# A change to a kernel

A Trainium2 kernel in raw Bass. Each change is traced through the code before it is run; then its result is given, and at the end why.

## The inputs

The reference program's inputs, by name, type and shape:

~~~text
x: float32 [2, 256, 512]
ctx_4096: float32 [2, 512, 512]
g_xattn: float32 [2]
g_ffn: float32 [2]
L0_xattn_Wq: float32 [512, 4096]
L0_xattn_Wk: float32 [512, 1024]
L0_xattn_Wv: float32 [512, 1024]
L0_xattn_Wo: float32 [4096, 512]
L0_xattn_q_norm_w: float32 [128]
L0_xattn_k_norm_w: float32 [128]
L0_ffn_gate_w: float32 [512, 8]
L0_ffn_up_w: float32 [512, 1024]
L0_ffn_down_w: float32 [1024, 512]
L0_ffn_fc1_w: float32 [512, 256]
L0_ffn_fc2_w: float32 [256, 512]
L0_ffn_expert_w: float32 [256, 256]
L0_ffn_ln_gamma: float32 [512]
L0_ffn_ln_beta: float32 [512]
L1_xattn_Wq: float32 [512, 512]
L1_xattn_Wk: float32 [512, 128]
L1_xattn_Wv: float32 [512, 128]
L1_xattn_Wo: float32 [512, 512]
L1_ffn_w_gate: float32 [256, 512]
L1_ffn_s_wgate: float32 [256]
L1_ffn_w_up: float32 [256, 512]
L1_ffn_s_wup: float32 [256]
L1_ffn_w_down: float32 [512, 256]
L1_ffn_s_wdown: float32 [512]
L1_ffn_inv_gate: float32 [512]
L1_ffn_inv_up: float32 [512]
L1_ffn_inv_inter: float32 [256]
~~~

## The kernel

This version passes the check below. Parts that the changes do not touch are left out, as marked.

~~~python
from contextlib import ExitStack
import concourse.bass as bass
from concourse import mybir
fp32 = mybir.dt.float32
f32r = mybir.dt.float32r
bf16 = mybir.dt.bfloat16
ALU = mybir.AluOpType
ACT = mybir.ActivationFunctionType
AX = mybir.AxisListType
P = 128
B, SQ, SC, HID = 2, 256, 512, 512
ROWS = B * SQ
# ... lines 13 to 15 left out
GRP = HEADS // KVH
SKV = SC + SQ
KVT = SKV // P
NKT = B * KVT
LATENT_TILES = [b * KVT + SC // P + i for b in range(B) for i in range(SQ // P)]
CTX_TILES = [b * KVT + i for b in range(B) for i in range(SC // P)]
D1 = HID // HEADS
INT0, LAT, NE = 1024, 256, 8
INT1 = 256
KV1 = KVH * D1
RMS_EPS, LN_EPS, QMAX = 1e-6, 1e-5, 127.0
ROUND = 12582912.0
def f32(ap):
    return ap.bitcast(fp32)
# ... lines 30 to 37 left out
def rsqrt_rows(pool, out, var, add, half, step, base=0):
    pool.tensor_scalar(out, var, add, None, ALU.add).then_inc(step, 1)
    pool.wait_ge(step, base + 1)
    pool.tensor_tensor(out, out, half, ALU.pow).then_inc(step, 1)
# ... lines 42 to 45 left out
def prep(nc, S, ctx, A):
    sb, sem = S.sb_in(ctx), S.sem_in(ctx)
    stage = sb("ctx_stage", [P, KT, B * SC], fp32)
# ... lines 49 to 51 left out
    half = sb("p_half", [P, RT], fp32)
    bank = [S.psum_in(ctx)(f"p_bank{i}", [P, 512], fp32) for i in range(2)]
# ... lines 54 to 57 left out
    with nc.Block() as block:
        @block.sync
        def _(sp):
            sp.dma_start(S.X[:], A.x.rearrange("b (t p) d -> p (b t) d", p=P)).then_inc(x_in, 16)
            S.load_wq(sp, 0)
            for b in range(B):
                sp.dma_start(stage[:, :, b * SC:(b + 1) * SC],
# ... lines 65 to 67 left out
        def _(pool):
# ... lines 69 to 77 left out
            zero = S.zero[:].unsqueeze(1).to_broadcast([P, KT, GRP * D0])
# ... lines 79 to 82 left out
        def _(act):
# ... lines 84 to 87 left out
            for t, tile in enumerate(LATENT_TILES):
                act.wait_ge(tr_done, t + 1)
                act.activation(S.kvH[:, :, tile * P:(tile + 1) * P],
                               bank[t % 2][:].rearrange("p (k n) -> p k n", k=KT), ACT.Copy).then_inc(hi_done, 1)
            for i, tile in enumerate(CTX_TILES):
                act.wait_ge(ctx_in[i // (SC // P)], 16)
# ... lines 94 to 98 left out
        def _(dve):
            dve.wait_ge(x_in, 16)
            layernorm_stats(dve, S.X, stats, mv, stats_done)
            dve.wait_ge(rstd_step, 2)
            for t in range(RT):
                dve.tensor_scalar(xn[:, t, :], S.X[:, t, :], mv[:, t, 0:1], rstd[:, t:t + 1],
                                  ALU.subtract, ALU.mult).then_inc(xn_done, 1)
            for t, tile in enumerate(LATENT_TILES):
                dve.wait_ge(hi_done, t + 1)
                dve.tensor_tensor(S.kvL[:, :, tile * P:(tile + 1) * P],
                                  bank[t % 2][:].rearrange("p (k n) -> p k n", k=KT),
                                  f32(S.kvH[:, :, tile * P:(tile + 1) * P]), ALU.subtract).then_inc(lo_done, 1)
            for i, tile in enumerate(CTX_TILES):
# ... lines 112 to 119 left out
        def _(pe):
            pe.wait_ge(const_done, 4)
            for t in range(RT):
# ... lines 123 to 125 left out
                for k in range(KT):
                    last = pe.transpose(bank[t % 2][:, k * P:(k + 1) * P], xn[:, t, k * P:(k + 1) * P], S.ident[:])
                last.then_inc(tr_done, 1)
def attn0(nc, S, ctx, A):
    sb, sem = S.sb_in(ctx), S.sem_in(ctx)
# ... lines 131 to 146 left out
    negmax, rsum = sb("negmax", [P, 16], fp32), sb("rsum", [P, 16], fp32)
    ps = S.psum_in(ctx)
    score = [ps(f"score{i}", [P, 1024], fp32) for i in range(2)]
    tbank = [ps(f"tbank{i}", [P, 512], fp32) for i in range(2)]
    obank = [ps(f"obank{i}", [P, 512], fp32) for i in range(2)]
    pbank = [score[i // 2][:, (i % 2) * 512:(i % 2 + 1) * 512] for i in range(4)]
    U, CH = 2 * GRP, 3
    order = [("q", 0), ("k", 0), ("k", 1), ("k", 2)]
    for u in range(U):
        if u % 2 == 0 and u // 2 + 1 < GRP:
            order.append(("q", u // 2 + 1))
        if u % 2 == 1 and u >= 3:
            order.append(("r", (u - 3) // 2))
        order += [("p", CH * u + j) for j in range(CH)]
    order.append(("r", GRP - 1))
    at = {name: i for i, name in enumerate(order)}
    TC = len(order)
# ... lines 164 to 170 left out
    pe_s, s_max, s_exp, r_inv = sem("pe_s"), sem("s_max"), sem("s_exp"), sem("r_inv")
# ... lines 172 to 178 left out
    with nc.Block() as block:
# ... lines 180 to 195 left out
        def _(pool):
            def split(hi, lo, stage, arrived, g, done):
                pool.wait_ge(arrived, 16 * g + 16)
                zero = S.zero[:].unsqueeze(1).to_broadcast(list(stage.shape))
# ... lines 200 to 240 left out
        def _(act):
# ... lines 242 to 274 left out
            def exp(g, m):
                act.wait_ge(s_max, 16 * g + m + 1)
                if m >= NP:
                    act.wait_ge(pe_t, TC * g + at["p", CH * (m // 2 - 1) - 1] + 1)
                act.activation(probs[:, m % NP, :], score[m % 2][:, 0:SKV], ACT.Exp, bias=negmax[:, m:m + 1],
                               accum_out=rsum[:, m:m + 1]).then_inc(s_exp, 1)
# ... lines 281 to 323 left out
        def _(dve):
# ... lines 325 to 328 left out
            def sum_squares(g, it):
# ... lines 330 to 332 left out
                dve.tensor_reduce(ss[:, a:a + n], sq[:, it % 3, 0:n], AX.X, ALU.add).then_inc(ss_done, 1)
# ... lines 334 to 336 left out
            def normalise(g, it):
                (rows, n), a = item(it), GRP * it
                dve.wait_ge(rn_done, NIT * g + it + 1)
                dve.tensor_tensor(rows, rows, rn[:, a:a + n].unsqueeze(2).to_broadcast([P, n, D0]),
# ... lines 341 to 345 left out
            def fill_items(g, first):
                for it in range(first, NIT):
# ... lines 348 to 365 left out
            def maximum(g, m):
                dve.wait_ge(pe_s, 16 * g + m + 1)
                dve.tensor_reduce(negmax[:, m:m + 1], score[m % 2][:, 0:SKV], AX.X, ALU.max,
                                  negate=True).then_inc(s_max, 1)
            def reciprocals(g, h):
                dve.wait_ge(s_exp, 16 * g + 4 * h + 4)
# ... lines 372 to 392 left out
            def add_out(g, t):
                dve.wait_ge(pe_wo, RT * g + t + 1)
                dve.scalar_tensor_tensor(S.X[:, t, :], obank[t % 2][:], S.tanh_g[:, 0:1], S.X[:, t, :],
# ... lines 396 to 424 left out
        def _(pe):
            def project_q(g, t):
                if t == 0:
                    pe.wait_ge(wq_split, NS * g + NS)
                cols = slice(LATENT_TILES[t] * P, (LATENT_TILES[t] + 1) * P)
# ... lines 430 to 433 left out
            def project_kv(g):
                pe.wait_ge(wkv_split, NS * g + NS)
                for c in range(NKV):
# ... lines 437 to 440 left out
                    for j in range(2):
                        cols = slice((2 * c + j) * P, (2 * c + j + 1) * P)
# ... lines 443 to 447 left out
            def transposes(g, name, ins):
# ... lines 449 to 451 left out
                for n, block_in in enumerate(ins):
# ... lines 453 to 461 left out
            def transpose_factors(g, h):
                pe.wait_ge(r_inv, GRP * g + h + 1)
                transposes(g, ("r", h), [rsum[:, 4 * h + n:4 * h + n + 1].to_broadcast([P, P]) for n in range(4)])
            def scores(g, u):
# ... lines 466 to 470 left out
                for m in (2 * u, 2 * u + 1):
                    if u:
                        pe.wait_ge(s_exp, 16 * g + m - 1)
                    q = slice(b * SQ + (m % 2) * P, b * SQ + (m % 2 + 1) * P)
                    for k0, n in ((0, 512), (512, 256)):
                        keys = slice(b * SKV + k0, b * SKV + k0 + n)
                        i = mm3(pe, score[m % 2][:, k0:k0 + n], (qTH[:, h, q], qTL[:, h, q]),
                                (kTH[:, keys], kTL[:, keys]), True, True)
                    i.then_inc(pe_s, 1)
            def transpose_probs(g, u, j):
                if j == 0:
                    pe.wait_ge(s_exp, 16 * g + 2 * u + 2)
                transposes(g, ("p", CH * u + j),
                           [probs[:, (2 * u + qt) % NP, (2 * j + kt) * P:(2 * j + kt + 1) * P]
                            for kt in range(2) for qt in range(2)])
            def times_v(g, u, j):
# ... lines 487 to 490 left out
                for kt in range(2):
                    key = b * KVT + 2 * j + kt
                    part = slice(kt * 256, (kt + 1) * 256)
                    i = mm3(pe, obank[h % 2][:, b * SQ:(b + 1) * SQ], (vH[:, key, :], vL[:, key, :]),
                            (ptH[:, c % NPT, part], ptL[:, c % NPT, part]), j == 0 and kt == 0, j == CH - 1 and kt == 1)
# ... lines 496 to 512 left out
            def output(g, t):
# ... lines 514 to 518 left out
                rows = slice(t * P, (t + 1) * P)
                for h in range(GRP):
                    i = mm3(pe, obank[t % 2][:], (oTH[:, h, rows], oTL[:, h, rows]),
# ... lines 522 to 550 left out
def ffn0(nc, S, ctx, A):
    sb, sem, ps = S.sb_in(ctx), S.sem_in(ctx), S.psum_in(ctx)
    NI, NL = INT0 // P, LAT // P
    upH, upL = sb("upH", [P, KT, INT0], f32r), sb("upL", [P, KT, INT0], f32r)
    downH, downL = sb("downH", [P, NI, HID], f32r), sb("downL", [P, NI, HID], f32r)
    fcH, fcL = sb("fcH", [P, KT * LAT], f32r), sb("fcL", [P, KT * LAT], f32r)
    (fc1H, fc1L), (fc2H, fc2L) = (tuple(w[:].rearrange("p (t n) -> p t n", n=n) for w in (fcH, fcL))
                                  for n in (LAT, HID))
    expertH, expertL = sb("expertH", [P, NL, LAT], f32r), sb("expertL", [P, NL, LAT], f32r)
    gateH, gateL = sb("gateH", [P, KT, NE], f32r), sb("gateL", [P, KT, NE], f32r)
    gamma, beta = sb("gamma", [P, HID], fp32), sb("beta", [P, HID], fp32)
    xnTH, xnTL = sb("f_xnTH", [P, KT, ROWS], f32r), sb("f_xnTL", [P, KT, ROWS], f32r)
    y = sb("f_y", [P, RT, HID], fp32)
    xn, relu = y, y
    (hTH, latTH, expTH), (hTL, latTL, expTL) = (
        (m[:, 0:NI * ROWS].rearrange("p (t n) -> p t n", n=ROWS),
         m[:, NI * ROWS:(NI + NL) * ROWS].rearrange("p (t n) -> p t n", n=ROWS),
         m[:, (NI + NL) * ROWS:(NI + 2 * NL) * ROWS].rearrange("p (t n) -> p t n", n=ROWS))
        for m in (kv[:].rearrange("p k n -> p (k n)") for kv in (S.kvH, S.kvL)))
    logits, top, route = sb("f_logits", [P, RT, NE], fp32), sb("f_top", [P, RT, 8], fp32), sb("f_route", [P, RT], fp32)
    stats, mv, rstd = sb("f_stats", [P, RT, 6], fp32), sb("f_mv", [P, RT, 2], fp32), sb("f_rstd", [P, RT], fp32)
    stats2, mv2, rstd2 = sb("f_stats2", [P, RT, 6], fp32), sb("f_mv2", [P, RT, 2], fp32), sb("f_rstd2", [P, RT], fp32)
# ... lines 573 to 579 stand in the diff
    logitsT, logitsT_done, pe_logits = sb("f_logitsT", [NE, ROWS], fp32), sem("logitsT_done"), sem("pe_logits")
    gate_stage = sb("gate_stage", [P, KT, NE], fp32)
    CHUNK = 1024
    wqo_flat, wkv_flat = (w[:].rearrange("p t n -> p (t n)") for w in (S.wqo_stage, S.wkv_stage))
    slots = [wqo_flat[:, 0:CHUNK], wqo_flat[:, CHUNK:2 * CHUNK], wkv_flat[:, 0:CHUNK]]
    quarters = [slice(i * INT0 // 4, (i + 1) * INT0 // 4) for i in range(4)]
    tiles = [slice(i * NI // 4, (i + 1) * NI // 4) for i in range(4)]
    chunks = ([("fc1", A.fc1_w, fc1H, fc1L)]
              + [(f"up{i}", A.up_w[:, quarters[i]], upH[:, :, quarters[i]], upL[:, :, quarters[i]]) for i in range(2)]
              + [("expert", A.expert_w, expertH[:], expertL[:])]
              + [(f"up{i}", A.up_w[:, quarters[i]], upH[:, :, quarters[i]], upL[:, :, quarters[i]]) for i in range(2, 4)]
              + [(f"down{i}", A.down_w[quarters[i], :], downH[:, tiles[i], :], downL[:, tiles[i], :]) for i in range(4)]
              + [("fc2", A.fc2_w, fc2H, fc2L)])
    ready = {c[0]: 2 * i + 2 for i, c in enumerate(chunks)}
    def staged(c):
        t, n = chunks[c][2].shape[1:]
        return slots[c % 3][:, 0:t * n].rearrange("p (t n) -> p t n", t=t)
    stats_done, rstd_step, xn_done, tr_done, xnT_done = sem("f_stats_done"), sem("f_rstd_step"), sem("f_xn_done"), sem("f_tr_done"), sem("f_xnT_done")
    xnT_lo, lat_lo, exp_lo = sem("f_xnT_lo"), sem("lat_lo"), sem("exp_lo")
    pe_up, relu_done, h_done, h_hi, h_lo = sem("pe_up"), sem("relu_done"), sem("h_done"), sem("h_hi"), sem("h_lo")
    pe_gate, logits_done, top_done, route_done = sem("pe_gate"), sem("logits_done"), sem("top_done"), sem("route_done")
    pe_lat, lat_done, pe_exp, exp_done = sem("pe_lat"), sem("lat_done"), sem("pe_exp"), sem("exp_done")
    pe_down, y_copied, pe_fc2, y_done = sem("pe_down"), sem("y_copied"), sem("pe_fc2"), sem("y_done")
    stats2_done, rstd2_step, affine_step = sem("stats2_done"), sem("rstd2_step"), sem("affine_step")
    with nc.Block() as block:
        @block.sync
        def _(sp):
            def load(c):
                if c >= 3:
                    sp.wait_ge(w_split, 2 * (c - 2))
                sp.dma_start(staged(c), chunks[c][1].rearrange("(t p) n -> p t n", p=P)).then_inc(slot_in[c % 3], 16)
            sp.dma_start(gate_stage[:], A.gate_w.rearrange("(t p) n -> p t n", p=P)).then_inc(w_in["gate"], 16)
            for c in range(3):
                load(c)
            sp.dma_start(gamma[:], A.ln_gamma.partition_broadcast(P)).then_inc(w_in["affine"], 16)
            sp.dma_start(beta[:], A.ln_beta.partition_broadcast(P)).then_inc(w_in["affine"], 16)
            for c in range(3, 5):
                load(c)
            for b in range(B):
                sp.wait_ge(k_lo, b + 1)
# ... lines 620 to 626 stand in the diff
                load(c)
            sp.wait_ge(w_split, 2 * len(chunks))
            sp.dma_start(S.wqo_stage[:], A.wq1.rearrange("(t p) n -> p t n", p=P)).then_inc(S.wq1_in, 16)
        @block.gpsimd
        def _(pool):
            def split(stage, hi, lo, done, base):
                zero = S.zero[:].unsqueeze(1).to_broadcast(list(lo.shape))
# ... lines 634 to 641 stand in the diff
            split(gate_stage[:], gateH[:], gateL[:], gate_split, 0)
            for c, (name, _, hi, lo) in enumerate(chunks):
                if name == "fc2":
                    pool.wait_ge(pe_lat, NL)
                pool.wait_ge(slot_in[c % 3], 16 * (c // 3 + 1))
                split(staged(c), hi, lo, w_split, 2 * c)
            for t in range(RT):
                for var, out, done, step in ((mv2, rstd2, stats2_done, rstd2_step),
                                             (S.mv1, S.rstd1, stats3_done, S.rstd1_step)):
                    pool.wait_ge(done, 2 * t + 2)
                    rsqrt_rows(pool, out[:, t:t + 1], var[:, t, 1:2], LN_EPS, S.neg_half[:, 0:1], step, 2 * t)
        @block.vector
        def _(dve):
            layernorm_stats(dve, S.X, stats, mv, stats_done)
            dve.wait_ge(rstd_step, 2)
            for t in range(RT):
                dve.tensor_scalar(xn[:, t, :], S.X[:, t, :], mv[:, t, 0:1], rstd[:, t:t + 1],
                                  ALU.subtract, ALU.mult).then_inc(xn_done, 1)
            for b in range(B):
                dve.wait_ge(k_hi, b + 1)
                dve.tensor_tensor(S.part[b][:, 1, :], bank[4 + b][:], f32(S.part[b][:, 0, :]),
                                  ALU.subtract).then_inc(k_lo, 1)
            for t in range(RT):
                dve.wait_ge(xnT_done, t + 1)
                dve.tensor_tensor(xnTL[:, :, t * P:(t + 1) * P], bank[t % 2][:].rearrange("p (k n) -> p k n", k=KT),
                                  f32(xnTH[:, :, t * P:(t + 1) * P]), ALU.subtract).then_inc(xnT_lo, 1)
            for i in range(NL):
                dve.wait_ge(lat_done, i + 1)
                dve.tensor_tensor(latTL[:, i, :], bank[i][:], f32(latTH[:, i, :]), ALU.subtract).then_inc(lat_lo, 1)
# ... lines 671 to 678 left out
            for i in range(NI):
# ... lines 680 to 683 left out
                if i == 1:
                    for e in range(NL):
                        dve.wait_ge(exp_done, e + 1)
                        dve.tensor_tensor(expTL[:, e, :], bank[6 + e][:], f32(expTH[:, e, :]), ALU.subtract).then_inc(exp_lo, 1)
# ... lines 688 to 694 left out
            for t in range(RT):
                dve.wait_ge(pe_fc2, t + 1)
                dve.wait_ge(y_copied, t + 1)
                dve.scalar_tensor_tensor(y[:, t, :], bank[4 + t][:], route[:, t:t + 1], y[:, t, :],
# ... lines 699 to 709 left out
                dve.scalar_tensor_tensor(S.X[:, t, :], y[:, t, :], S.tanh_g[:, 2:3], S.X[:, t, :],
                                         ALU.mult, ALU.add).then_inc(affine_step, 1)
                dve.wait_ge(affine_step, 3 * t + 3)
                tile_stats(S.X[:, t, :], stats[:, t, :], S.mv1[:, t, :], stats3_done, 2 * t)
        @block.scalar
        def _(act):
            for b in range(B):
                act.wait_ge(pe_k, b + 1)
                act.activation(S.part[b][:, 0, :], bank[4 + b][:], ACT.Copy).then_inc(k_hi, 1)
            for c in range(2):
                act.wait_ge(pe_v, c + 1)
                act.activation(S.v_rows[:, 4 * c:4 * c + 4, :], bank[6 + c][:].rearrange("p (t n) -> p t n", t=4),
                               ACT.Copy).then_inc(v_done, 1)
            for t in range(RT):
                act.wait_ge(tr_done, t + 1)
                act.activation(xnTH[:, :, t * P:(t + 1) * P], bank[t % 2][:].rearrange("p (k n) -> p k n", k=KT),
                               ACT.Copy).then_inc(xnT_done, 1)
            act.wait_ge(pe_gate, 1)
            act.activation(logitsT[:], bank[2][0:NE, :], ACT.Copy).then_inc(logitsT_done, 1)
            for i in range(NL):
                act.wait_ge(pe_lat, i + 1)
                act.activation(latTH[:, i, :], bank[i][:], ACT.Copy).then_inc(lat_done, 1)
            act.wait_ge(pe_logits, 1)
            act.activation(logits[:].rearrange("p t n -> p (t n)"), bank[3][:, 0:RT * NE], ACT.Copy).then_inc(logits_done, 1)
# ... lines 734 to 736 left out
            for i in range(NI):
# ... lines 738 to 740 left out
                act.activation(relu[:, i % RT, :], bank[4 + i % 2][:], ACT.Relu).then_inc(relu_done, 1)
                if i:
                    h_hi_part(i - 1)
                if i == 1:
                    for e in range(NL):
                        act.wait_ge(pe_exp, e + 1)
                        act.activation(expTH[:, e, :], bank[6 + e][:], ACT.Copy).then_inc(exp_done, 1)
            h_hi_part(NI - 1)
            for t in range(RT):
# ... lines 750 to 752 left out
                act.activation(y[:, t, :], bank[t][:], ACT.Copy).then_inc(y_copied, 1)
        @block.tensor
        def _(pe):
            pe.wait_ge(S.wkv1_split, 2)
            for b in range(B):
                cols = slice(b * SKV, b * SKV + SC)
                for k in range(KT):
                    i = mm3(pe, bank[4 + b][:], (S.wkvH[:, k, 0:KV1], S.wkvL[:, k, 0:KV1]),
                            (S.kvH[:, k, cols], S.kvL[:, k, cols]), k == 0, k == KT - 1)
                i.then_inc(pe_k, 1)
            for c in range(2):
                for j in range(4):
                    tile = CTX_TILES[4 * c + j]
                    cols = slice(tile * P, (tile + 1) * P)
                    for k in range(KT):
                        i = mm3(pe, bank[6 + c][:, j * KV1:(j + 1) * KV1], (S.kvH[:, k, cols], S.kvL[:, k, cols]),
                                (S.wkvH[:, k, KV1:2 * KV1], S.wkvL[:, k, KV1:2 * KV1]), k == 0, k == KT - 1)
                i.then_inc(pe_v, 1)
            for t in range(RT):
# ... lines 772 to 774 left out
                for k in range(KT):
                    i = pe.transpose(bank[t % 2][:, k * P:(k + 1) * P], xn[:, t, k * P:(k + 1) * P], S.ident[:])
# ... lines 777 to 779 left out
            for k in range(KT):
                i = mm3(pe, bank[2][0:NE, :], (gateH[:, k, :], gateL[:, k, :]), (xnTH[:, k, :], xnTL[:, k, :]),
# ... lines 782 to 784 left out
            def from_xn(out, wH, wL, j):
                cols = slice(j * P, (j + 1) * P)
# ... lines 787 to 789 left out
            for j in range(NL):
                from_xn(bank[j][:], fc1H, fc1L, j).then_inc(pe_lat, 1)
            pe.wait_ge(logitsT_done, 1)
            for t in range(RT):
                i = pe.transpose(bank[3][:, t * NE:(t + 1) * NE], logitsT[:, t * P:(t + 1) * P], S.ident[0:NE, 0:NE])
            i.then_inc(pe_logits, 1)
            pe.wait_ge(k_lo, B)
            def up_tile(j):
# ... lines 798 to 801 left out
                from_xn(bank[4 + j % 2][:], upH, upL, j).then_inc(pe_up, 1)
# ... lines 803 to 807 left out
            for j in range(NL):
                cols = slice(j * P, (j + 1) * P)
                for k in range(NL):
                    i = mm3(pe, bank[6 + j][:], (expertH[:, k, cols], expertL[:, k, cols]),
# ... lines 812 to 818 left out
            for t in range(RT):
                rows = slice(t * P, (t + 1) * P)
                for k in range(NI):
# ... lines 822 to 825 left out
                    i = mm3(pe, bank[t][:], (hTH[:, k, rows], hTL[:, k, rows]), (downH[:, k, :], downL[:, k, :]),
# ... lines 827 to 830 left out
                for k in range(NL):
                    i = mm3(pe, bank[4 + t][:], (expTH[:, k, rows], expTL[:, k, rows]), (fc2H[:, k, :], fc2L[:, k, :]),
                            k == 0, k == NL - 1)
                i.then_inc(pe_fc2, 1)
class Ffn1:
    def __init__(self, nc, S, ctx, A, free):
        sb, sem = S.sb_in(ctx), S.sem_in(ctx)
        self.S, self.A, self.free = S, A, free
# ... lines 839 to 860 left out
        S = self.S
        return ([(S.wqo_stage[:, k, :], self.wguH[:, k, :], self.wguL[:, k, :]) for k in range(KT)]
                + [(self.wdn_stage[:, k, :], self.wdnH[:, k, :], self.wdnL[:, k, :]) for k in range(INT1 // P)])
    def loads(self, sp):
        A, S = self.A, self.S
        for half, src in enumerate((A.w_gateT, A.w_upT)):
            sp.dma_start(S.wqo_stage[:, :, half * INT1:(half + 1) * INT1],
# ... lines 868 to 880 left out
    def sync(self, sp):
        for t in range(RT):
            sp.wait_ge(self.out_ready, t + 1)
            sp.dma_start(self.A.out.rearrange("b (t p) d -> p (b t) d", p=P)[:, t, :],
                         self.S.X[:, t, :]).then_inc(self.stored, 16)
# ... lines 886 to 892 left out
    def vector(self, dve, add_out, x_add):
        S, free = self.S, self.free
        q, gate, up = free.q, free.gate, free.up
        def statistics(t):
            add_out(t)
            dve.wait_ge(x_add, t + 1)
            dve.bn_stats(self.stats[:, t, :], S.X[:, t, :]).then_inc(self.stats_done, 1)
            dve.wait_ge(self.stats_done, 2 * t + 1)
            dve.bn_aggr(self.mv[:, t, :], self.stats[:, t, :]).then_inc(self.stats_done, 1)
        def layernorm(t):
            dve.wait_ge(self.rstd_step, 2 * t + 2)
            dve.tensor_scalar(self.xb[:, t, :], S.X[:, t, :], self.mv[:, t, 0:1], self.rstd[:, t:t + 1],
                              ALU.subtract, ALU.mult).then_inc(self.xb_done, 1)
        def quantise(rows, scale, inv, step, done, base):
            n = rows.shape[1]
            dve.tensor_reduce(scale, rows, AX.X, ALU.max, apply_absolute_value=True).then_inc(step, 1)
# ... lines 909 to 913 left out
            for i in range(n):
                dve.tensor_scalar(rows[:, i, :], rows[:, i, :], inv[:, i:i + 1], ROUND, ALU.mult, ALU.add).then_inc(step, 1)
            dve.wait_ge(step, base + 3 + n)
            dve.tensor_scalar(rows, rows, ROUND + QMAX, ROUND - QMAX, ALU.min, ALU.max).then_inc(done, 1)
# ... lines 918 to 920 left out
        def gate_up(t):
            dve.wait_ge(self.pe_gu, 2 * t + 2)
            bank = free.obank[t % 2]
            dve.scalar_tensor_tensor(gate[:, t, :], bank[:, 0:INT1], self.scale[:, t, 0:1], self.s_gate[:],
                                     ALU.mult, ALU.mult).then_inc(self.gate_done, 1)
            dve.scalar_tensor_tensor(up[:, t, :], bank[:, INT1:2 * INT1], self.scale[:, t, 1:2], self.s_up[:],
# ... lines 927 to 946 left out
    def gpsimd(self, pool):
        S, free = self.S, self.free
# ... lines 949 to 951 left out
        def weights(t):
            pool.wait_ge(self.xb_done, t + 1)
            for i, w in enumerate((self.inv_gate, self.inv_up)):
# ... lines 955 to 964 left out
        def output(t):
            pool.wait_ge(self.tmp_done, t + 1)
            pool.tensor_tensor(S.X[:, t, :], S.X[:, t, :], free.tmp[:, t, :], ALU.add).then_inc(self.out_ready, 1)
        pool.wait_ge(self.vec_in, 6 * 16)
        pool.tensor_tensor(self.s_down[:], self.s_down[:], S.tanh_g[:, 3:4].to_broadcast([P, HID]),
                           ALU.mult).then_inc(self.gated, 1)
        self.stagger(((rsqrt, 0), (weights, 1), (weights2, 4), (output, 5), (swiglu, 3)))
    def scalar(self, act):
# ... lines 973 to 976 left out
        def copy_qT(t):
            for i in range(2):
                act.wait_ge(self.pe_qT, 2 * t + i + 1)
                act.activation(free.qT[:, i, :, t * P:(t + 1) * P], free.score[i][:].rearrange("p (k n) -> p k n", k=KT),
                               ACT.Copy, bias=-ROUND).then_inc(self.qT_done, 1)
        def copy_q2T(t):
            act.wait_ge(self.pe_q2T, t + 1)
            act.activation(self.q2T[:, :, t * P:(t + 1) * P], free.score[t % 2][:, 0:INT1].rearrange("p (k n) -> p k n", n=P),
                           ACT.Copy, bias=-ROUND).then_inc(self.q2T_done, 1)
        self.stagger(((exp, 3), (copy_qT, 2), (copy_q2T, 4)))
    def tensor(self, pe):
        S, free = self.S, self.free
        def transpose_q(t):
            pe.wait_ge(self.q_done, t + 1)
            for i in range(2):
# ... lines 992 to 995 left out
                for k in range(KT):
                    x = pe.transpose(free.score[i][:, k * P:(k + 1) * P], free.q[:, t, i, k * P:(k + 1) * P], S.ident[:])
                x.then_inc(self.pe_qT, 1)
        def gate_up(t):
            if t >= 2:
                pe.wait_ge(self.up_done, t - 1)
            for i in range(2):
                pe.wait_ge(self.qT_done, 2 * t + i + 1)
                cols = slice(i * INT1, (i + 1) * INT1)
# ... lines 1005 to 1009 left out
        def transpose_q2(t):
# ... lines 1011 to 1014 left out
            for k in range(INT1 // P):
                x = pe.transpose(free.score[t % 2][:, k * P:(k + 1) * P], self.q2[:, t, k * P:(k + 1) * P], S.ident[:])
            x.then_inc(self.pe_q2T, 1)
        def down(t):
            pe.wait_ge(self.q2T_done, t + 1)
            for k in range(INT1 // P):
                for w in (self.wdnH, self.wdnL):
                    x = pe.matmul(free.halves[t], self.q2T[:, k, t * P:(t + 1) * P], w[:, k, :],
                                  start=k == 0 and w is self.wdnH, stop=k == INT1 // P - 1 and w is self.wdnL)
            x.then_inc(self.pe_down, 1)
        pe.wait_ge(self.w_lo, len(self.w_pieces()))
        self.stagger(((transpose_q, 2), (gate_up, 2), (transpose_q2, 4), (down, 4)))
def attn1(nc, S, ctx, A):
    sb, sem, ps = S.sb_in(ctx), S.sem_in(ctx), S.psum_in(ctx)
    SCT = SC // P
    wq = S.wqo_stage
    wo = sb("a_wo", [P, KT, HID], fp32)
    part, kS, v_rows = S.part, S.kS, S.v_rows
    qS = sb("a_qS", [P, 2, GRP, ROWS], f32r)
    VW = 32
    vcol = sb("a_vcol", [P, 2, B * SCT, VW], fp32)
    NE_ = 2 * GRP
    expo = sb("a_exp", [P, NE_, SCT * SQ], fp32)
    o_rows, oT = sb("a_o_rows", [P, RT, HID], fp32), sb("a_oT", [P, KT, ROWS], fp32)
# ... lines 1039 to 1045 stand in the diff
    halves = [scoreT[i // 2][:, (i % 2) * 512:(i % 2 + 1) * 512] for i in range(4)]
    q_dram = nc.dram_tensor("q_scratch", (2, HID, ROWS), fp32, kind="Internal").ap()
    wo_in = sem("a_wo_in")
    zeroed, ones_set = sem("a_zeroed"), sem("a_ones_set")
    xn_done, tr_done, xnT_done = sem("a_xn_done"), sem("a_tr_done"), sem("a_xnT_done")
    pe_q, q_hi, q_lo = sem("a_pe_q"), sem("a_q_hi"), sem("a_q_lo")
# ... lines 1052 to 1058 stand in the diff
    U = 2 * GRP
    NU = 2 * U
# ... lines 1061 to 1067 stand in the diff
        turn(0, True, False)
        with eng.Fori(1, TURNS - 1) as i:
            turn(i, False, False)
        turn(TURNS - 1, False, True)
    free = Shared()
    free.q, free.qT, free.tmp = expo[:, 0:RT, :].rearrange("p t (i n) -> p t i n", i=2), qS, o_rows
    free.score, free.obank, free.halves = score, obank, halves
    free.gate, free.up = (oT[:, 2 * i:2 * i + 2, :].rearrange("p k n -> p (k n)").rearrange("p (t n) -> p t n", t=RT)
                          for i in range(2))
    free.wguH, free.wguL = (m[:].rearrange("p k n -> p (k n)")[:, 0:KT * 2 * INT1]
                            .rearrange("p (k n) -> p k n", k=KT) for m in (S.kvH, S.kvL))
    ffn = Ffn1(nc, S, ctx, A, free)
    with nc.Block() as block:
# ... lines 1081 to 1090 stand in the diff
                sp.wait_ge(q_lo, t + 1)
                for r in range(2):
                    sp.dma_start(q_dram[r, t * P:(t + 1) * P, :], f32(part[t % 2][:, r, :])).then_inc(q_out[t % 2], 16)
                if t == 0:
                    sp.wait_ge(q_out[0], 32)
                    load_q(0, 0)
                    load_q(1, 1)
            for stored in q_out:
                sp.wait_ge(stored, 32 * NQ // 2)
            ffn.loads(sp)
            with sp.Fori(1, TURNS) as i:
                for s in range(2):
                    sp.wait_ge(pe_sT, NU * i - U + U * s)
                    S.load_k(sp, 2 * i + s, s)
                    load_q(2 * i + s, s)
            ffn.sync(sp)
        @block.gpsimd
# ... lines 1108 to 1115 stand in the diff
        def _(act):
            for t in range(RT):
                act.wait_ge(tr_done, t + 1)
                act.activation(xnT[:, :, t * P:(t + 1) * P], score[t % 2][:].rearrange("p (k n) -> p k n", k=KT),
                               ACT.Copy).then_inc(xnT_done, 1)
            for t in range(NQ):
                act.wait_ge(pe_q, t + 1)
                if t >= 2:
                    act.wait_ge(q_out[t % 2], 32)
                act.activation(part[t % 2][:, 0, :], halves[t], ACT.Copy, scale=float(D1) ** -0.5).then_inc(q_hi, 1)
            def copy_o(r, c):
                act.wait_ge(pe_pv, r + 1)
                act.activation(o_quad[:, c, :], obank[c][:, 0:SQ], ACT.Copy).then_inc(o_copied, 1)
            def turn(i, first, last):
                for v in range(NU):
                    n, r = NU * i + v, QUADS * i + v // GRP
                    if v % GRP == 2 and (not first or v >= GRP):
                        copy_o(r - 1, (v // GRP - 1) % 2)
                    act.wait_ge(pe_sT, n + 1)
                    if v % GRP == 0 and (not first or v >= NE_):
                        act.wait_ge(pe_pv, r - 1)
                    act.activation(expo[:, v % NE_, :], scoreT[v % 2][:], ACT.Exp).then_inc(s_exp, 1)
# ... lines 1138 to 1140 left out
            copy_o(QUADS * TURNS - 1, 1)
            for t in range(RT):
                act.wait_ge(pe_t, t + 1)
                act.activation(oT[:, :, t * P:(t + 1) * P], score[t % 2][:].rearrange("p (k n) -> p k n", k=KT),
                               ACT.Copy).then_inc(oT_done, 1)
            ffn.scalar(act)
        @block.vector
        def _(dve):
            dve.tensor_copy(ident_r[:], S.ident[:]).then_inc(ident_set, 1)
            dve.wait_ge(S.rstd1_step, 2 * RT)
            for t in range(RT):
                dve.tensor_scalar(xn[:, t, :], S.X[:, t, :], S.mv1[:, t, 0:1], S.rstd1[:, t:t + 1],
                                  ALU.subtract, ALU.mult).then_inc(xn_done, 1)
            for t in range(NQ):
                dve.wait_ge(q_hi, t + 1)
                dve.scalar_tensor_tensor(part[t % 2][:, 1, :], halves[t], float(D1) ** -0.5, f32(part[t % 2][:, 0, :]),
                                         ALU.mult, ALU.subtract).then_inc(q_lo, 1)
            def window(g, s):
                dve.tensor_copy(vcol[:, s, :, 0:D1], v_rows[:, :, bass.ds(g * D1, D1)]).then_inc(win, 1)
# ... lines 1160 to 1174 stand in the diff
                    if v == 12 and not last:
                        dve.wait_ge(pe_pv, QUADS * i + 2)
                        window(2 * i + 2, 0)
                    if last and v < len(ffn.w_pieces()):
                        ffn.split_lo(dve, v)
            def finish_quad(i, r, w):
                b, g = w % 2, 2 * i + w // 2
                heads = obank[w % 2][:, SQ:2 * SQ].rearrange("p (t h d) -> p t h d", t=2, h=GRP)
                dve.wait_ge(pe_oT, r + 1)
                dve.reciprocal(o_inv[:, w % 2], heads[:, :, :, D1]).then_inc(o_step, 1)
                dve.wait_ge(o_step, 2 * r + 1)
                dve.tensor_tensor(
                    o_rows[:, 2 * b:2 * b + 2, bass.ds(g * GRP * D1, GRP * D1)].rearrange("p t (h d) -> p t h d", d=D1),
                    heads[:, :, :, 0:D1], o_inv[:, w % 2].unsqueeze(3).to_broadcast([P, 2, GRP, D1]), ALU.mult).then_inc(o_step, 1)
            dve.wait_ge(ones_set, 1)
            window(0, 0)
# ... lines 1191 to 1197 stand in the diff
                                         ALU.mult, ALU.add).then_inc(x_add, 1)
            ffn.vector(dve, add_out, x_add)
        @block.tensor
        def _(pe):
            for t in range(RT):
                pe.wait_ge(xn_done, t + 1)
                if t >= 2:
                    pe.wait_ge(xnT_done, t - 1)
                for k in range(KT):
                    i = pe.transpose(score[t % 2][:, k * P:(k + 1) * P], xn[:, t, k * P:(k + 1) * P], S.ident[:])
                i.then_inc(tr_done, 1)
            pe.wait_ge(xnT_done, RT)
            pe.wait_ge(S.wq1_in, 16)
            for t in range(NQ):
                for k in range(KT):
                    i = pe.matmul(halves[t], wq[:, k, t * P:(t + 1) * P], xnT[:, k, :], start=k == 0, stop=k == KT - 1)
                i.then_inc(pe_q, 1)
            def scores(n, v, i):
                s, b, j = unit(v)
                if v % U == 0:
                    pe.wait_ge(stack_in[s], STACK * i + STACK)
# ... lines 1219 to 1243 stand in the diff
                    pe.wait_ge(win, 2 * i + s + 1)
                if not first or w >= 2:
                    pe.wait_ge(o_step, 2 * r - 2)
                pe.wait_ge(s_exp, GRP * r + GRP)
                for kt in range(SCT):
                    for j in range(GRP):
                        x = pe.matmul(obank[w % 2][VW * j:VW * (j + 1), 0:SQ], vcol[:, s, b * SCT + kt, :],
                                      expo[:, (GRP * w + j) % NE_, kt * SQ:(kt + 1) * SQ],
                                      start=kt == 0, stop=kt == SCT - 1)
                x.then_inc(pe_pv, 1)
            def transpose_o(r, c):
                pe.wait_ge(o_copied, r + 1)
                for t in range(2):
                    x = pe.transpose(obank[c][:, SQ + t * P:SQ + (t + 1) * P], o_quad[:, c, t * P:(t + 1) * P], S.ident[:])
                x.then_inc(pe_oT, 1)
            def turn(i, first, last):
                for v in range(NU):
                    n, r = NU * i + v, QUADS * i + v // GRP
# ... lines 1262 to 1276 stand in the diff
            for t in range(RT):
                if t >= 2:
                    pe.wait_ge(oT_done, t - 1)
                for k in range(KT):
                    x = pe.transpose(score[t % 2][:, k * P:(k + 1) * P], o_rows[:, t, k * P:(k + 1) * P], S.ident[:])
                x.then_inc(pe_t, 1)
            pe.wait_ge(wo_in, 16)
            for t in range(RT):
                pe.wait_ge(oT_done, t + 1)
                for k in range(KT):
                    x = pe.matmul(halves[t], oT[:, k, t * P:(t + 1) * P], wo[:, k, :], start=k == 0, stop=k == KT - 1)
                x.then_inc(pe_wo, 1)
            ffn.tensor(pe)
def flamingo(nc, A):
    outer = ExitStack()
    S = Shared()
    with outer:
        S.sb_in = lambda c: lambda name, shape, dt: c.enter_context(nc.sbuf_tensor(name, shape, dt))
        S.psum_in = lambda c: lambda name, shape, dt: c.enter_context(nc.psum_tensor(name, shape, dt))
        S.sem_in = lambda c: lambda name: outer.enter_context(nc.semaphore(name))
        sb, sem = S.sb_in(outer), S.sem_in(outer)
        S.X = sb("x_rows", [P, RT, HID], fp32)
        S.ident = sb("ident", [P, P], fp32)
        S.neg_half = sb("neg_half", [P, 8], fp32)
        S.zero = sb("zero", [P, 1], fp32)
        S.tanh_g = sb("tanh_g", [P, 4], fp32)
        S.wqk = sb("wqk", [P, 1], fp32)
        S.kvH, S.kvL = sb("kvT_hi", [P, KT, NKT * P], f32r), sb("kvT_lo", [P, KT, NKT * P], f32r)
        with ExitStack() as stages:
            ssb = S.sb_in(stages)
            S.wqo_stage = ssb("wqo_stage", [P, KT, GRP * D0], fp32)
            S.wkv_stage = ssb("wkv_stage", [P, KT, 2 * D0], fp32)
            S.wq_in, S.wkv_in, S.wo_in = sem("wq_in"), sem("wkv_in"), sem("wo_in")
            wq_v = A.wq0.rearrange("(t p) n -> p t n", p=P)
            wkv_v = A.wkv0.rearrange("(t p) n -> p t n", p=P)
            wo_v = A.wo0.rearrange("(h p) n -> p h n", p=P)
            S.load_wq = lambda sp, g: sp.dma_start(S.wqo_stage[:], wq_v[:, :, bass.ds(g * GRP * D0, GRP * D0)]).then_inc(S.wq_in, 16)
            S.load_wkv = lambda sp, g: sp.dma_start(S.wkv_stage[:], wkv_v[:, :, bass.ds(g * 2 * D0, 2 * D0)]).then_inc(S.wkv_in, 16)
            S.load_wo = lambda sp, g: sp.dma_start(S.wqo_stage[:], wo_v[:, bass.ds(g * GRP, GRP), :]).then_inc(S.wo_in, 16)
            S.wkvH, S.wkvL = ssb("wkvH", [P, KT, 2 * D0], f32r), ssb("wkvL", [P, KT, 2 * D0], f32r)
            S.wkv1_in, S.wkv1_split, S.wq1_in = sem("wkv1_in"), sem("wkv1_split"), sem("wq1_in")
            S.wq_split = sem("wq_split")
            with ExitStack() as queries:
                S.wqH, S.wqL = (S.sb_in(queries)(f"wq{part}", [P, KT, GRP * D0], f32r) for part in "HL")
                for phase in (prep, attn0):
                    with ExitStack() as c:
                        phase(nc, S, c, A)
            S.part = [ssb(f"part{i}", [P, 2, 512], f32r) for i in range(2)]
            S.v_rows, S.kS = ssb("v_rows", [P, B * (SC // P), KV1], fp32), ssb("kS", [P, 2, B * SC], f32r)
            S.mv1, S.rstd1 = ssb("mv1", [P, RT, 2], fp32), ssb("rstd1", [P, RT], fp32)
# ... lines 1327 to 1333 stand in the diff
            for phase in (ffn0, attn1):
                with ExitStack() as c:
                    phase(nc, S, c, A)
_DIRECT = {'x': 'x', 'g_xattn': 'g_xattn', 'g_ffn': 'g_ffn', 'L0_xattn_Wq': 'wq0', 'L0_xattn_Wo': 'wo0',
           'L0_xattn_q_norm_w': 'q_norm_w', 'L0_xattn_k_norm_w': 'k_norm_w', 'L0_ffn_gate_w': 'gate_w',
           'L0_ffn_up_w': 'up_w', 'L0_ffn_down_w': 'down_w', 'L0_ffn_fc1_w': 'fc1_w', 'L0_ffn_fc2_w': 'fc2_w',
           'L0_ffn_expert_w': 'expert_w', 'L0_ffn_ln_gamma': 'ln_gamma', 'L0_ffn_ln_beta': 'ln_beta',
           'L1_xattn_Wq': 'wq1', 'L1_xattn_Wo': 'wo1', 'L1_ffn_s_wgate': 's_wgate', 'L1_ffn_s_wup': 's_wup',
           'L1_ffn_s_wdown': 's_wdown', 'L1_ffn_inv_gate': 'inv_gate', 'L1_ffn_inv_up': 'inv_up',
           'L1_ffn_inv_inter': 'inv_inter'}
def kernel(**inputs):
    import numpy as _np
    import concourse.bacc as _bacc
    from concourse import mybir as _mybir
    from concourse.bass_utils import run_bass_kernel_spmd as _run
    a = {name: _np.asarray(v) for name, v in inputs.items()}
    laid = {short: a[name] for name, short in _DIRECT.items()}
    laid['ctxT'] = a['ctx_4096'].transpose(0, 2, 1)
    laid['wkv0'] = _np.concatenate([a['L0_xattn_Wk'].reshape(HID, KVH, D0), a['L0_xattn_Wv'].reshape(HID, KVH, D0)],
# ... lines 1353 to 1362 left out
    A.__dict__['out'] = nc.dram_tensor("out_x", (B, SQ, HID), _mybir.dt.float32, kind="ExternalOutput").ap()
# ... lines 1364 to 1366 left out
~~~

## The check

Each version is built for the chip and then run in the instruction-level simulator with its race detector on. The run must end, and the outputs must be finite and agree with the reference within bounds. A version can fail by a data race, a semaphore race, a deadlock, NaN or inf, wrong values, a read of memory that it has not written, or a refusal by the build. The simulator fills memory that was never written with NaN and refuses most reads of bytes that still belong to an earlier tile.

## Change 1, to the kernel above

~~~diff
--- before.py
+++ after.py
@@ -573,7 +573,7 @@
     bank = [ps(f"f_bank{i}", [P, 512], fp32) for i in range(8)]
     pe_k, k_hi, k_lo = sem("pe_k"), sem("k_hi"), sem("k_lo")
     pe_v, v_done = sem("pe_v"), sem("v_rows_done")
-    k_zeroed, stats3_done = sem("k_zeroed"), sem("stats3_done")
+    stats3_done = sem("stats3_done")
     w_in = {n: sem(f"{n}_in") for n in ("gate", "affine")}
     slot_in = [sem(f"w_slot_in{i}") for i in range(3)]
     gate_split, w_split = sem("gate_split"), sem("w_split")
@@ -620,7 +620,6 @@
                 for r in range(2):
                     sp.dma_start(S.k_dram[r, :, b * SC:(b + 1) * SC], f32(S.part[b][:, r, :])).then_inc(S.k_out, 16)
             sp.wait_ge(S.k_out, 64)
-            sp.wait_ge(k_zeroed, 1)
             for s in range(2):
                 S.load_k(sp, s, s)
             for c in range(5, len(chunks)):
@@ -634,8 +633,6 @@
                 pool.tensor_tensor(hi, stage, zero, ALU.add).then_inc(done, 1)
                 pool.wait_ge(done, base + 1)
                 pool.tensor_tensor(lo, stage, f32(hi), ALU.subtract).then_inc(done, 1)
-            pool.memset(f32(S.kS[64:P, :, :]), 0.0).then_inc(k_zeroed, 1)
-            pool.wait_ge(k_zeroed, 1)
             pool.wait_ge(stats_done, 2 * RT)
             rsqrt_rows(pool, rstd[:], mv[:, :, 1], LN_EPS, S.neg_half[:, 0:RT], rstd_step)
             pool.wait_ge(w_in["gate"], 16)
@@ -1039,7 +1036,8 @@
     xn, xnT = o_rows, oT
     ident_r = sb("a_ident_r", [P, P], f32r)
     o_quad, o_inv = sb("a_o_quad", [P, 2, SQ], fp32), sb("a_o_inv", [P, 2, 2, GRP], fp32)
-    negmax = sb("a_negmax", [P, 4], f32r)
+    MB = 4
+    negmax = sb("a_negmax", [P, 2 * MB], f32r)
     score = [ps(f"a_score{i}", [P, 512], fp32) for i in range(2)]
     scoreT = [ps(f"a_scoreT{i}", [P, 1024], fp32) for i in range(2)]
     obank = [ps(f"a_obank{i}", [P, 512], fp32) for i in range(2)]
@@ -1052,7 +1050,7 @@
     q_out = [sem(f"a_q_out{i}") for i in range(2)]
     stack_in = S.stack_in
     win = sem("a_win")
-    pe_s, s_max, ident_set = sem("a_pe_s"), sem("a_s_max"), sem("a_ident_set")
+    pe_s, pe_m, s_max, ident_set = sem("a_pe_s"), sem("a_pe_m"), sem("a_s_max"), sem("a_ident_set")
     pe_sT, s_exp, pe_pv = (sem(f"a_{n}") for n in ("pe_sT", "s_exp", "pe_pv"))
     o_copied, pe_oT, o_step = sem("a_o_copied"), sem("a_pe_oT"), sem("a_o_step")
     pe_t, oT_done, pe_wo, x_add = sem("a_pe_t"), sem("a_oT_done"), sem("a_pe_wo"), sem("a_x_add")
@@ -1061,7 +1059,9 @@
     QUADS = NU // GRP
     TURNS = KVH // 2
     NQ = KT
-    STACK = 8 * 16
+    STACK = 16 * 16
+    H = P // 2
+    low, high = slice(0, H), slice(H, P)
     def unit(v):
         return v % NU // U, v % U // GRP, v % GRP
     def turns(eng, turn):
@@ -1081,10 +1081,9 @@
         @block.sync
         def _(sp):
             sp.dma_start(wo[:], A.wo1.rearrange("(t p) n -> p t n", p=P)).then_inc(wo_in, 16)
-            sp.wait_ge(zeroed, 2)
             def load_q(g, s):
-                for n in range(4):
-                    heads = q_dram[n // 2].rearrange("(h d) n -> d h n", d=D1)
+                for n in range(8):
+                    heads = q_dram[n // 2 % 2].rearrange("(h d) n -> d h n", d=D1)
                     sp.dma_start(f32(qS[D1 * n:D1 * (n + 1), s, :, :]),
                                  heads[:, bass.ds(g * GRP, GRP), :]).then_inc(stack_in[s], 16)
             for t in range(NQ):
@@ -1108,8 +1107,6 @@
         def _(pool):
             pool.memset(vcol[:], 0.0).then_inc(zeroed, 1)
             pool.wait_ge(zeroed, 1)
-            pool.memset(f32(qS[64:P, :, :, :]), 0.0).then_inc(zeroed, 1)
-            pool.wait_ge(zeroed, 2)
             pool.memset(vcol[:, :, :, D1:D1 + 1], 1.0).then_inc(ones_set, 1)
             ffn.gpsimd(pool)
         @block.scalar
@@ -1160,15 +1157,15 @@
             def maxima(n, v):
                 for t in range(2):
                     dve.wait_ge(pe_s, 2 * n + t + 1)
-                    dve.tensor_reduce(negmax[:, 2 * (v % 2) + t:2 * (v % 2) + t + 1], score[t][:], AX.X, ALU.max,
+                    dve.tensor_reduce(negmax[:, 2 * (v % MB) + t:2 * (v % MB) + t + 1], score[t][:], AX.X, ALU.max,
                                       negate=True).then_inc(s_max, 1)
             def turn(i, first, last):
                 for v in range(NU):
                     n, r = NU * i + v, QUADS * i + v // GRP
                     if not (last and v == NU - 1):
                         maxima(n + 1, (v + 1) % NU)
-                    if v % GRP == 3 and (not first or v >= GRP):
-                        finish_quad(i, r - 1, v // GRP - 1)
+                    if v % GRP == 0 and (not first or v >= 2 * GRP):
+                        finish_quad(i, r - 2, v // GRP - 2)
                     if v == 4 and not first:
                         dve.wait_ge(pe_pv, QUADS * i)
                         window(2 * i + 1, 1)
@@ -1191,7 +1188,8 @@
             window(1, 1)
             maxima(0, 0)
             turns(dve, turn)
-            finish_quad(TURNS - 1, QUADS * TURNS - 1, QUADS - 1)
+            for w in (QUADS - 2, QUADS - 1):
+                finish_quad(TURNS - 1, QUADS * (TURNS - 1) + w, w)
             def add_out(t):
                 dve.wait_ge(pe_wo, t + 1)
                 dve.scalar_tensor_tensor(S.X[:, t, :], halves[t], S.tanh_g[:, 1:2], S.X[:, t, :],
@@ -1219,25 +1217,34 @@
                 for t in range(2):
                     if not (isinstance(n, int) and n == 0):
                         pe.wait_ge(s_max, 2 * n + t - 1)
-                    q = b * SQ + t * P
-                    pe.matmul(score[t][:], qS[:, s, j, q:q + P], kS[:, s, b * SC:(b + 1) * SC],
+                    q, rows = b * SQ + t * P, (low, high)[t]
+                    pe.matmul(score[t][:], qS[rows, s, j, q:q + P], kS[rows, s, b * SC:(b + 1) * SC],
                               start=True, stop=True).then_inc(pe_s, 1)
+            def add_maxima(v, order, stop):
+                for t in range(2):
+                    m = negmax[:, 2 * (v % MB) + t:2 * (v % MB) + t + 1]
+                    for half, rows in enumerate((low, high)):
+                        bank = scoreT[v % 2][:, 512 * order[half]:512 * (order[half] + 1)]
+                        q = t * P + H * half
+                        x = pe.matmul(bank.rearrange("p (k q) -> p k q", k=2)[:, :, q:q + H],
+                                      m[rows].to_broadcast([H, P]), ident_r[rows, rows].unsqueeze(1).to_broadcast([H, 2, H]),
+                                      start=False, stop=stop and t == 1)
+                return x
             def scores_T(n, v, first):
                 s, b, j = unit(v)
                 if not first or v >= 2:
                     pe.wait_ge(s_exp, n - 1)
+                for k in range(2):
+                    for half, rows in enumerate((low, high)):
+                        key = b * SC + (2 * half + k) * P
+                        pe.matmul(scoreT[v % 2][:, 512 * half + k * SQ:512 * half + (k + 1) * SQ], kS[rows, s, key:key + P],
+                                  qS[rows, s, j, b * SQ:(b + 1) * SQ], start=k == 0, stop=False)
+            def begin_maxima(n, v):
                 pe.wait_ge(s_max, 2 * n + 2)
-                for kt in range(0, SCT, 2):
-                    bank = scoreT[v % 2][:, kt * SQ:(kt + 2) * SQ]
-                    for t in range(2):
-                        pe.matmul(bank.rearrange("p (k q) -> p k q", k=2)[:, :, t * P:(t + 1) * P],
-                                  negmax[:, 2 * (v % 2) + t:2 * (v % 2) + t + 1].to_broadcast([P, P]),
-                                  ident_r[:].unsqueeze(1).to_broadcast([P, 2, P]), start=t == 0, stop=False)
-                    for k in range(2):
-                        key = b * SC + (kt + k) * P
-                        x = pe.matmul(bank[:, k * SQ:(k + 1) * SQ], kS[:, s, key:key + P],
-                                      qS[:, s, j, b * SQ:(b + 1) * SQ], start=False, stop=k == 1)
-                x.then_inc(pe_sT, 1)
+                add_maxima(v, (0, 1), False).then_inc(pe_m, 1)
+            def finish_maxima(n, v):
+                pe.wait_ge(pe_m, n + 1)
+                add_maxima(v, (1, 0), True).then_inc(pe_sT, 1)
             def times_v(r, w, i, first):
                 s, b = w // 2, w % 2
                 if b == 0:
@@ -1262,15 +1269,19 @@
                     if not (last and v == NU - 1):
                         scores(n + 1, (v + 1) % NU, i if v < NU - 1 else i + 1)
                     scores_T(n, v, first)
+                    if not first or v >= 1:
+                        finish_maxima(n - 1, (v - 1) % NU)
+                    begin_maxima(n, v)
                     if not first or v >= GRP:
-                        if v % GRP == 1:
+                        if v % GRP == 2:
                             times_v(r - 1, (v // GRP - 1) % QUADS, i if v >= GRP else i - 1, first)
-                        if v % GRP == 2:
+                        if v % GRP == 3:
                             transpose_o(r - 1, (v // GRP - 1) % 2)
             pe.wait_ge(q_lo, NQ)
             pe.wait_ge(ident_set, 1)
             scores(0, 0, 0)
             turns(pe, turn)
+            finish_maxima(NU * TURNS - 1, NU - 1)
             times_v(QUADS * TURNS - 1, QUADS - 1, TURNS - 1, False)
             transpose_o(QUADS * TURNS - 1, 1)
             pe.wait_ge(o_step, 2 * QUADS * TURNS)
@@ -1327,7 +1338,7 @@
             S.k_dram = nc.dram_tensor("k_scratch", (2, KV1, B * SC), fp32, kind="Internal").ap()
             S.k_out, S.rstd1_step, S.stack_in = sem("k_out"), sem("rstd1_step"), [sem(f"stack_in{i}") for i in range(2)]
             def load_k(sp, g, s):
-                for n in range(4):
+                for n in range(8):
                     sp.dma_start(f32(S.kS[D1 * n:D1 * (n + 1), s, :]),
                                  S.k_dram[n % 2, bass.ds(g * D1, D1), :]).then_inc(S.stack_in[s], 16)
             S.load_k = load_k
~~~

### Trace

**Step 1. Hunks in order.**
- ffn0 semaphores: `k_zeroed` goes.
- ffn0 sync: the `k_zeroed` wait before the initial `load_k` goes.
- ffn0 gpsimd: the memset of `kS[64:P]` and its wait go.
- attn1 tiles: `negmax` grows from 4 to 8 columns, `MB = 4`.
- Semaphore `pe_m` is added.
- `STACK` becomes 256; `H`, `low`, `high` are added.
- `load_q`: 8 DMAs, the `zeroed` wait goes.
- attn1 gpsimd: the `qS[64:P]` memset goes.
- DVE: `maxima` slot is `v % MB`; `finish_quad` moves to `v % GRP == 0`, two quads behind; the tail finishes two quads.
- PE: `scores`, `scores_T`, `add_maxima`, `begin_maxima`, `finish_maxima`; `times_v` and `transpose_o` move one unit later; a tail `finish_maxima` is added.
- `load_k`: 8 DMAs.

**Step 2. Constants.** Eight blocks of D1 rows filling 128 partitions give D1 = 16, HEADS = 32. With KV1 = 128, KVH = 8, GRP = 4. So U = 8, NU = 16, QUADS = 4, TURNS = 4, NE_ = 8, SCT = 4.

**Step 3. Are all 128 rows written without the memsets?** `load_k` writes rows 16n to 16n+15 for n = 0..7, and so does `load_q`. Row blocks of q are hi, hi, lo, lo, hi, hi, lo, lo (`n // 2 % 2`). Those of k are hi, lo, hi, lo, repeated. Each 64-row half holds all four products once. A K = 64 matmul on one half equals the old product with zero rows. The PE's first read waits `stack_in[s] >= STACK*i + STACK` = 256 = 16 DMAs of 16, which is exactly 8 plus 8. No memset remains for those DMAs to be ordered against. `zeroed` still reaches 1 for `vcol`, whose wait stays. No `k_zeroed` wait survives in the printed lines.

**Step 4. Refilling a slot.** SP waits `pe_sT >= 16i - 8 + 8s`. `pe_sT` now rises in `finish_maxima`, later than `scores` and `scores_T` of that unit. For i = 1, s = 0 the count 8 means units 0..7, all readers of slot 0. Could the later signal starve `scores(16)`, issued in PE turn 15? `finish(7)` sits in turn 8, so no. For s = 1 the count 16 comes from `finish(15)` in turn 16, and the data are needed by `scores(24)` in turn 23. Both are reached.

**Step 5. Indices of the transposed scores.** `key = b*SC + (2*half+k)*P` goes to column 512·half + 256k, the old kt·SQ. Bank 0 gets only low-row matmuls and bank 1 only high-row ones. `start=k == 0` clears the bank's bits; k = 1 finds them clear and overwrites. All 512 columns then have their bits set, so every later maximum adds, as the Trainium skill's PSUM page describes for a write without `first_mm`.

**Step 6. Does each query get its maximum exactly once per bank?** With order (0,1), low goes to bank 0 at q = 0 and 128, high to bank 1 at q = 64 and 192. With order (1,0), low goes to bank 1 at 0 and 128, high to bank 0 at 64 and 192. Each bank has four 64-column pieces in both k groups. `ident_r[rows, rows]` is the 64×64 diagonal block, so column c gets negmax of row c of that half. Shapes: lhsT [64,128], rhs [64,2,64], output [128,2,64]. Partition starts 0 and 64 are legal row tiles. `ident_r` is ready through `ident_set`.

**Step 7. Two row tiles in one bank.** The warning is that different row tiles writing one bank at once collide. In `scores`, t = 0 uses `score[0]` and t = 1 uses `score[1]`; the tiles never swap. In `scoreT`, `finish` sends high to bank 0 after low wrote it. `pe.wait_ge(pe_m, n + 1)` covers that: the increment is on the last matmul of `begin`, and the TensorE page says matmuls complete in program order and one increment on the last is sound. Next, `scores_T(n+1)` sends low into bank 0 where `finish(n-1)` sent high. It waits `s_exp >= n`, so exp n-1 is done, which waited `pe_sT >= n`. Between `scores_T(n)` and `finish(n-1)` the `scoreT` tensors differ. For units 0 and 1, `q_lo >= NQ` closes the earlier use through `halves`.

**Step 8. The negmax ring.** `maxima(m)` overwrites the slot last read by `finish(m-4)`, in PE turn m-3. It waits for `scores(m)`, issued in turn m-1, hence after that read. Slot m = 4 is freed by `finish(0)` in turn 1, while `scores(4)` is in turn 3. Four divides 16, so the wrap is even.

**Step 9. PE, ACT and DVE progress.** Turn n of PE: `scores(n+1)` needs maxima(n), which DVE issued one turn before. `scores_T(n)` needs exps to n-2, which need `finish(n-2)` of turn n-1. `finish(n-1)` needs only `begin(n-1)`. At n = 4r+2, ACT holds at `copy_o(r-1)` until `times_v(r-1)`, now in PE turn 4r+2. That waits `s_exp >= 4r`, already issued by ACT. The next `scores_T(4r+3)` needs s_exp 4r+2, met by exps before the hold. `transpose_o(r-1)` in turn 4r+3 needs `o_copied`, which precedes exp 4r+2. No cycle.

**Step 10. `finish_quad`.** First turn: v = 8, 12 give quads 0, 1. Turn 1: v = 0 gives quad 2 with w = -2, so b = 0, g = 2i-1, bank 0; v = 4 gives quad 3, w = -1, b = 1, g = 2i-1. Last turn ends at quad 13; the tail does 14 and 15. `transpose_o(r-2)` sits in PE turn 4r-1, ahead of DVE turn 4r. `times_v(rr)` waits `o_step >= 2rr-2`, i.e. quad rr-2 finished, so the same `obank` is neither overwritten nor read together. The tail's 28 is met by quad 13.

**Step 11. Other rings.** `expo`: ACT at v = 4r waits `pe_pv >= r-1`, met in PE turn 4r-2. `o_quad[c]`: `copy_o(rr)` waits for `times_v(rr)`, issued after `transpose_o(rr-2)`. `window(2i+1,1)` at v = 4 needs `pe_pv` 4i, from turn 16i+2; at v = 12 it needs 4i+2, from v = 10. Both are earlier.

**Step 12. Tail and resources.** `finish_maxima(63, 15)` waits `pe_m` 64 and lifts `pe_sT` to 64; exp 63 then gives `s_exp` 64 for `times_v(15)`. Semaphores net to zero; `negmax` grows by 16 bytes per partition. The last stop flags cover only part of each bank, but `last_mm` has no effect on the hardware. How the builder takes float32r operands at partition 64 is not stated in the Trainium skill beyond the start-partition rule, which holds.

**Step 13. Weighing.** No fault was found. The riskiest new access is `finish_maxima` writing with the other row tile into a bank that `begin_maxima` wrote, closed by `pe.wait_ge(pe_m, n + 1)`. The remaining doubt lies with the row-tiled matmuls in the build and the race detector. The forecast is a pass.

Verdict before the run: it passes the check (chance of passing: 84 in 100).

### Result

The version passed the check. It also gave the right result on a Trainium2 chip.

## Why change 1 passed

A near version failed with a data race:

~~~text
PsumBankConflict: PSUM bank conflict (core 0): PE WRITE(a_scoreT0) and the earlier PE WRITE(a_scoreT0) both use PSUM bank 3, partitions 0-31, and nothing orders them: the earlier instruction is PE instruction #5424 and engine PE is only synchronized with PE instructions through #5416. PSUM collision: two Tensor Engine matmuls from different row tiles (stationary operands at SBUF partitions 64 and 0, tiling mode 64x128) write the same PSUM bank quadrant (partitions 0-127 and 0-127) without ordering. The PE array runs different row tiles of one tiling mode concurrently; on trn2 this is NRT error 1004 (PSUM_COLLISION) at 4 or more fp32 columns per matmul and silently wrong sums at 1-2 columns.
[cut]
~~~

From that version to this one:

~~~diff
--- before.py
+++ after.py
@@ -1051,5 +1051,5 @@
     stack_in = S.stack_in
     win = sem("a_win")
-    pe_s, s_max, ident_set = sem("a_pe_s"), sem("a_s_max"), sem("a_ident_set")
+    pe_s, pe_m, s_max, ident_set = sem("a_pe_s"), sem("a_pe_m"), sem("a_s_max"), sem("a_ident_set")
     pe_sT, s_exp, pe_pv = (sem(f"a_{n}") for n in ("pe_sT", "s_exp", "pe_pv"))
     o_copied, pe_oT, o_step = sem("a_o_copied"), sem("a_pe_oT"), sem("a_o_step")
@@ -1240,7 +1240,9 @@
                         pe.matmul(scoreT[v % 2][:, 512 * half + k * SQ:512 * half + (k + 1) * SQ], kS[rows, s, key:key + P],
                                   qS[rows, s, j, b * SQ:(b + 1) * SQ], start=k == 0, stop=False)
+            def begin_maxima(n, v):
                 pe.wait_ge(s_max, 2 * n + 2)
-                add_maxima(v, (0, 1), False)
-            def finish_T(v):
+                add_maxima(v, (0, 1), False).then_inc(pe_m, 1)
+            def finish_maxima(n, v):
+                pe.wait_ge(pe_m, n + 1)
                 add_maxima(v, (1, 0), True).then_inc(pe_sT, 1)
             def times_v(r, w, i, first):
@@ -1267,7 +1269,8 @@
                     if not (last and v == NU - 1):
                         scores(n + 1, (v + 1) % NU, i if v < NU - 1 else i + 1)
+                    scores_T(n, v, first)
                     if not first or v >= 1:
-                        finish_T((v - 1) % NU)
-                    scores_T(n, v, first)
+                        finish_maxima(n - 1, (v - 1) % NU)
+                    begin_maxima(n, v)
                     if not first or v >= GRP:
                         if v % GRP == 2:
@@ -1279,6 +1282,5 @@
             scores(0, 0, 0)
             turns(pe, turn)
-            pe.wait_ge(s_exp, NU * TURNS - 1)
-            finish_T(NU - 1)
+            finish_maxima(NU * TURNS - 1, NU - 1)
             times_v(QUADS * TURNS - 1, QUADS - 1, TURNS - 1, False)
             transpose_o(QUADS * TURNS - 1, 1)
~~~

The easiest place to break is `finish_maxima`. With order `(1, 0)` it sends the `low` row tile into the half of `scoreT` that `begin_maxima` wrote from `high`, and the reverse. The PSUM page and the message give the rule: matmuls from different row tiles of one tiling mode must not write one bank and quadrant at once, and software must order them. Matmuls finishing in program order does not stop their overlap.

`add_maxima(v, (0, 1), False).then_inc(pe_m, 1)` followed by `pe.wait_ge(pe_m, n + 1)` orders the swap. `scores_T` writes each bank with the same row tile that `begin_maxima` then uses. The buffer's next user sits behind `pe.wait_ge(s_exp, n - 1)`, which also covers the swap back.

The near version had neither the increment nor the wait. Between its two `add_maxima` calls for one unit stood, for all but the last two units, the next `scores`, whose `s_max` waits rest on earlier score matmuls, and in some turns `times_v` or `transpose_o`; for the last unit a wait on `s_exp` stood there instead of `scores`. None of these waits covers the first call's matmuls. Its message names two PE writes to `a_scoreT0`, stationary operands at partitions 64 and 0, with PE synchronized only through #5416 and the earlier write at #5424. The pair is likely an `add_maxima` of the first order against one of the second. The new version also issues `scores_T(n, v, first)` before the finish, so other work lies between increment and wait; any gain in time is not run.

The trace in hindsight. Step 7 decided it: it found the row-tile swap and closed it with `pe.wait_ge(pe_m, n + 1)` and the `s_exp` wait. The recounts hold: 16 DMAs give 256, `pe_m` ends at 64, the tail's `o_step` need of 28 is met by 14 finished quads, and `negmax` grows by 16 bytes per partition. Step 2 infers HEADS, whose line is left out, from the eight blocks of D1 rows. The pass settles step 12's doubt about float32r operands at partition 64 for the build, and the chip run gave the right result with them.

To carry over. When a matmul is split into row tiles of one tiling mode that swap PSUM banks, check that each bank quadrant's change of row tile follows a wait covering the last matmul of the other tile, or an explicit drain; program order on the Tensor Engine does not prevent the overlap.
